# Data-dependent attention branch: handshake semaphores raised by one step on entry, with the loop waits renumbered to match

A Trainium2 kernel in raw Bass, reviewed for correctness before it was run.

## The reference

~~~python
import numpy as np
import jax
import jax.numpy as jnp
def _softmax(x, axis=-1):
    return jax.nn.softmax(x, axis=axis)
def _gelu(x):
    return jax.nn.gelu(x, approximate=True)
def _silu(x):
    return jax.nn.silu(x)
def _sigmoid(x):
    return jax.nn.sigmoid(x)
def _layernorm(x, axis=-1, eps=1e-05):
    m = jnp.mean(x, axis=axis, keepdims=True)
    v = jnp.var(x, axis=axis, keepdims=True)
    return (x - m) / jnp.sqrt(v + eps)
def _scatter_add(tgt, idx, src, axis=0):
    return tgt.at[idx].add(src)
def _segment_sum(src, seg, n):
    return jax.ops.segment_sum(src, seg, n)
kernel_name = 'mk_adj_preln_d2_adj_r2_83f32d'
def setup_inputs(seed: int=0):
    np.random.seed(seed)
    _w = jnp.asarray
    def _rec_inputs():
        import jax
        import jax.numpy as jnp
        _gk = jax.random.key(seed)
        x = 0.5 + 0.2887 * jax.random.normal(jax.random.fold_in(_gk, 1), (2048, 512), jnp.float32)
        _a = jax.random.bernoulli(jax.random.fold_in(_gk, 2), 0.000976562, (2048, 2048))
        _a = jnp.logical_or(_a, jnp.eye(2048, dtype=bool))
        _af = _a.astype(jnp.float32)
        _af = _af * jax.random.uniform(jax.random.fold_in(_gk, 3), (2048, 2048), jnp.float32, 0.05, 1)
        adj = _af
        return (x, adj)
    x, adj = _rec_inputs()
    def _L0_gnn_setup():
        import jax, jax.numpy as jnp
        import numpy as np
        NBITS = 4
        N_NODES = 4096
        IN_F = 512
        OUT_F = 512
        def _act_quant(x, alpha, b):
            n = float(2 ** b - 1)
            xd = x / alpha
            xc = jnp.minimum(xd, 1.0)
            xq = jnp.round(xc * n) / n
            return xq * alpha
        def _weight_quant(w, alpha, b):
            n = float(2 ** b - 1)
            wd = w / alpha
            wc = jnp.clip(wd, -1.0, 1.0)
            wq = jnp.round(jnp.abs(wc) * n) / n * jnp.sign(wc)
            return wq * alpha
        key = jax.random.key(seed)
        k1, k2, k3 = jax.random.split(key, 3)
        stdv = 1.0 / np.sqrt(OUT_F)
        inp = {'input': jax.random.uniform(k1, (N_NODES, IN_F), dtype=jnp.float32), 'adj': jax.random.uniform(k2, (N_NODES, N_NODES), dtype=jnp.float32), 'adj_scaling_factor': jnp.float32(2.0), 'weight': jax.random.uniform(k3, (IN_F, OUT_F), minval=-stdv, maxval=stdv, dtype=jnp.float32), 'wgt_alpha': jnp.float32(3.0), 'act_alpha': jnp.float32(1.0), 'act_alpha2': jnp.float32(1.0)}
        return inp
    _L0_gnn_all = _L0_gnn_setup()
    _L0_gnn_in = {k: v for k, v in _L0_gnn_all.items() if k in ('adj_scaling_factor', 'weight', 'wgt_alpha', 'act_alpha', 'act_alpha2')}
    del _L0_gnn_all
    def _L1_gnn_setup():
        import jax, jax.numpy as jnp
        import numpy as np
        N, H, E, HEADS = (1500, 512, 10000, 8)
        DK = H // HEADS
        key = jax.random.key(seed)
        k1, k2, k3, k4 = jax.random.split(key, 4)
        inst_feature = jax.random.normal(k1, (N, H), dtype=jnp.float32)
        rel_pair_index = jax.random.randint(k2, (E, 2), 0, N, dtype=jnp.int64)
        agg = jnp.zeros((N, N), dtype=jnp.float32)
        agg = agg.at[rel_pair_index[:, 0], rel_pair_index[:, 1]].set(1.0)
        agg = agg.at[jnp.arange(N), jnp.arange(N)].set(1.0)
        std = float(np.sqrt(2.0 / (H + DK)))
        Wq = jax.random.normal(k3, (H, H), dtype=jnp.float32) * std
        Wk = jax.random.normal(k4, (H, H), dtype=jnp.float32) * std
        bq = jnp.zeros((H,), dtype=jnp.float32)
        bk = jnp.zeros((H,), dtype=jnp.float32)
        return {'inst_feature': inst_feature, 'aggregator_matrix': agg, 'rel_pair_index': rel_pair_index, 'Wq': Wq, 'bq': bq, 'Wk': Wk, 'bk': bk}
    _L1_gnn_all = _L1_gnn_setup()
    _L1_gnn_in = {k: v for k, v in _L1_gnn_all.items() if k in ('rel_pair_index', 'Wq', 'bq', 'Wk', 'bk')}
    del _L1_gnn_all
    return {'x': x, 'adj': adj, 'L0_gnn_adj_scaling_factor': _L0_gnn_in['adj_scaling_factor'], 'L0_gnn_weight': _L0_gnn_in['weight'], 'L0_gnn_wgt_alpha': _L0_gnn_in['wgt_alpha'], 'L0_gnn_act_alpha': _L0_gnn_in['act_alpha'], 'L0_gnn_act_alpha2': _L0_gnn_in['act_alpha2'], 'L1_gnn_rel_pair_index': _L1_gnn_in['rel_pair_index'], 'L1_gnn_Wq': _L1_gnn_in['Wq'], 'L1_gnn_bq': _L1_gnn_in['bq'], 'L1_gnn_Wk': _L1_gnn_in['Wk'], 'L1_gnn_bk': _L1_gnn_in['bk']}
def reference(x, adj, L0_gnn_adj_scaling_factor, L0_gnn_weight, L0_gnn_wgt_alpha, L0_gnn_act_alpha, L0_gnn_act_alpha2, L1_gnn_rel_pair_index, L1_gnn_Wq, L1_gnn_bq, L1_gnn_Wk, L1_gnn_bk):
    import jax
    import jax.numpy as jnp
    def _L0_gnn_ref(input, adj, adj_scaling_factor, weight, wgt_alpha, act_alpha, act_alpha2):
        import jax, jax.numpy as jnp
        import numpy as np
        NBITS = 4
        N_NODES = 4096
        IN_F = 512
        OUT_F = 512
        def _act_quant(x, alpha, b):
            n = float(2 ** b - 1)
            xd = x / alpha
            xc = jnp.minimum(xd, 1.0)
            xq = jnp.round(xc * n) / n
            return xq * alpha
        def _weight_quant(w, alpha, b):
            n = float(2 ** b - 1)
            wd = w / alpha
            wc = jnp.clip(wd, -1.0, 1.0)
            wq = jnp.round(jnp.abs(wc) * n) / n * jnp.sign(wc)
            return wq * alpha
        bit = NBITS
        wb = bit - 1
        mean = jax.lax.stop_gradient(jnp.mean(weight))
        std = jax.lax.stop_gradient(jnp.std(weight, ddof=1))
        w_norm = (weight - mean) / std
        weight_q = _weight_quant(w_norm, wgt_alpha, wb)
        x = _act_quant(input, act_alpha, bit)
        wgt_delta = wgt_alpha / (2 ** (bit - 1) - 1)
        act_delta = act_alpha / (2 ** bit - 1)
        support = jnp.matmul(x / act_delta, weight_q / wgt_delta)
        support = support * act_delta * wgt_delta
        support = jax.nn.relu(support)
        support_q = _act_quant(support, act_alpha2, bit)
        support_delta = act_alpha2 / (2 ** bit - 1)
        output = jnp.matmul(adj / adj_scaling_factor, support_q / support_delta)
        return output * adj_scaling_factor * support_delta
    def _L1_gnn_ref(inst_feature, aggregator_matrix, rel_pair_index, Wq, bq, Wk, bk):
        import jax, jax.numpy as jnp
        import numpy as np
        N, H, E, HEADS = (1500, 512, 10000, 8)
        DK = H // HEADS
        n = inst_feature.shape[0]
        sub = rel_pair_index[:, 0]
        obj = rel_pair_index[:, 1]
        q = (inst_feature[sub] @ Wq.T + bq).reshape(-1, HEADS, DK)
        k = (inst_feature[obj] @ Wk.T + bk).reshape(-1, HEADS, DK)
        att = ((q * k).sum(-1) / np.sqrt(DK)).T.astype(inst_feature.dtype)
        scores = jnp.zeros((HEADS, n, n), dtype=inst_feature.dtype)
        scores = scores.at[:, sub, obj].set(att)
        mask = (1.0 - aggregator_matrix).astype(bool)
        scores = jnp.where(mask[None], -jnp.inf, scores)
        di = jnp.arange(n)
        scores = scores.at[:, di, di].set(1e-07)
        attn = jax.nn.softmax(scores, axis=2)
        aggregator_factor = attn.sum(axis=0) / HEADS
        return aggregator_factor @ inst_feature
    h = jnp.maximum(_layernorm(x, axis=-1), 0.0)
    x = x + _L0_gnn_ref(h, adj, L0_gnn_adj_scaling_factor, L0_gnn_weight, L0_gnn_wgt_alpha, L0_gnn_act_alpha, L0_gnn_act_alpha2)
    h = jnp.maximum(_layernorm(x, axis=-1), 0.0)
    x = x + _L1_gnn_ref(h, adj, L1_gnn_rel_pair_index, L1_gnn_Wq, L1_gnn_bq, L1_gnn_Wk, L1_gnn_bk)
    return x
_drawn_inputs = setup_inputs
def setup_inputs(seed=0):
    import zlib
    import numpy as np
    out = dict(_drawn_inputs(seed))
    spreads = {'L1_gnn_bq': (0.0, 0.1), 'L1_gnn_bk': (0.0, 0.1)}
    factors = {}
    for name, (base, spread) in spreads.items():
        noise = np.random.default_rng([zlib.crc32(name.encode()), seed]).standard_normal(out[name].shape)
        drawn = base * np.exp(spread * noise) if base else spread * noise
        out[name] = jnp.asarray(drawn.astype(out[name].dtype))
    for name, factor in factors.items():
        out[name] = (out[name] * factor).astype(out[name].dtype)
    return out
~~~

## The kernel before

This version passed the check below.

~~~python
from contextlib import ExitStack
import concourse.bass as bass
from concourse import mybir
ALU = mybir.AluOpType
ACT = mybir.ActivationFunctionType
AX_X = mybir.AxisListType.X
F32 = mybir.dt.float32
F32R = mybir.dt.float32r
BF16 = mybir.dt.bfloat16
I32 = mybir.dt.int32
P = 128
EPS = 1e-5
ROUND = 1.5 * 2.0**23
ACT_LEVELS = 15.0
WGT_LEVELS = 7.0
S_SCALE, S_WA, S_AA, S_AA2 = range(4)
C_RWA, C_RAA, C_RAA2, C_RSC, C_QIN, C_SUP0, C_SUP, C_OUT0, C_OUT = range(9)
def gnn_kernel(nc, x, adj, adj_t, adj_diag, weight, scalars, pairs, wq_t, bq, wk_t, bk, is_pair, out):
    N, D = x.shape
    T = N // P
    KD = D // P
    GT = 4
    G = T // GT
    CHUNK = T * P
    NE = pairs.shape[0]
    EP = next(p for p in range(P, 0, -1) if NE % p == 0)
    EC = NE // EP
    HEADS = 8
    DK = D // HEADS
    RAW = 3
    PARTS = 3
    ctx = ExitStack()
    with ctx:
        def sb(name, shape, dt):
            return ctx.enter_context(nc.sbuf_tensor(name, shape, dt))
        def ps(name, shape, dt):
            return ctx.enter_context(nc.psum_tensor(name, shape, dt))
        def align(at):
            return (at + 31) // 32 * 32
        def over(name, shape, dt, at):
            return nc.alloc_sbuf_tensor_at(name, shape, dt, offset=at)
        def sem(name):
            return ctx.enter_context(nc.semaphore(name))
        x_sb = sb("x_sb", [P, T, D], F32)
        sup_at = align(nc.sbuf_base)
        sup = sb("sup", [P, T, D], F32R)
        h2 = sb("h2", [P, T, D], F32)
        raw = sb("raw", [P, RAW, CHUNK], F32)
        parts_at = align(nc.sbuf_base)
        hi = sb("hi", [P, PARTS, CHUNK], F32R)
        lo = sb("lo", [P, PARTS, CHUNK], F32R)
        is_one_at = align(nc.sbuf_base)
        is_one = sb("is_one", [P, CHUNK], BF16)
        w_sb = sb("w_sb", [P, KD, D], F32)
        w_q = sb("w_q", [P, KD, D], BF16)
        relu_x = sb("relu_x", [P, 2, D], F32)
        h_q = sb("h_q", [P, 2, D], BF16)
        h_qT = sb("h_qT", [P, 2, D], BF16)
        z_sup = sb("z_sup", [P, 2, D], F32)
        out_sb = sb("out_sb", [P, 3, D], F32)
        ident = sb("ident", [P, P], BF16)
        ones = sb("ones", [P, P], F32)
        sc = sb("sc", [P, 4], F32)
        cn = sb("cn", [P, 9], F32)
        diag = sb("diag", [P, T], F32)
        diag_is = sb("diag_is", [P, T], BF16)
        ones_in = sb("ones_in", [P, T + 1], F32)
        ones_row = sb("ones_row", [P, 2], F32)
        flag = sb("flag", [P, 1], I32)
        w_st = sb("w_st", [P, KD, 6], F32)
        w_mv = sb("w_mv", [P, 2], F32)
        w_sm = sb("w_sm", [P, 8], F32)
        st = sb("st", [P, T, 6], F32)
        mv = sb("mv", [P, T, 2], F32)
        ve = sb("ve", [P, T], F32)
        sd = sb("sd", [P, T], F32)
        rs = sb("rs", [P, T], F32)
        nt = sb("nt", [P, T], F32)
        nm = sb("nm", [P, T], F32)
        row = 4 * N
        kT = over("kT", [P, KD, N], F32, sup_at)
        qT = over("qT", [P, KD, N], F32, parts_at)
        wqT_sb = over("wqT_sb", [P, KD, D], F32, parts_at + 4 * row)
        wkT_sb = over("wkT_sb", [P, KD, D], F32, parts_at + 5 * row)
        on_diag = over("on_diag", [P, N], F32, parts_at + 4 * row)
        attn_T = over("attn_T", [P, N], F32, parts_at + 5 * row)
        iota = over("iota", [P, N], mybir.dt.int16, is_one_at)
        attn = w_sb[:, :, :].rearrange("p k d -> p (k d)")
        ident32 = sb("ident32", [P, P], F32)
        bias_q = sb("bias_q", [P, KD], F32)
        bias_k = sb("bias_k", [P, KD], F32)
        pair_sb = over("pair_sb", [P, EC, 2], I32, parts_at)
        pair_at = over("pair_at", [P, EC], I32, parts_at + row)
        row_id = sb("row_id", [P, 1], F32)
        soft = sb("soft", [P, 4], F32)
        acc = [ps(f"acc{b}", [P, D], F32) for b in range(8)]
        ps_S = [acc[6], acc[7]]
        psT = [acc[4][:, :].bitcast(BF16)[:, 0:D], acc[5][:, :].bitcast(BF16)[:, 0:D]]
        x_in = [sem(f"x_in{g}") for g in range(G)]
        w_in = sem("w_in")
        sc_in = sem("sc_in")
        diag_in = sem("diag_in")
        adj_in = [sem(f"adj_in{b}") for b in range(RAW)]
        const_ready = sem("const_ready")
        ident_zero = sem("ident_zero")
        dve_chain = sem("dve_chain")
        w_sum = sem("w_sum")
        w_tot = sem("w_tot")
        w_var = sem("w_var")
        w_sd = sem("w_sd")
        wq_ready = sem("wq_ready")
        var_ready = sem("var_ready")
        sd_ready = sem("sd_ready")
        norm_ready = sem("norm_ready")
        relu_ready = sem("relu_ready")
        hq_ready = sem("hq_ready")
        hqT_in_psum = sem("hqT_in_psum")
        hqT_ready = sem("hqT_ready")
        sup_in_psum = sem("sup_in_psum")
        z_ready = sem("z_ready")
        sup_ready = sem("sup_ready")
        hi_ready = sem("hi_ready")
        lo_ready = sem("lo_ready")
        first_lo_ready = sem("first_lo_ready")
        ones_counted = sem("ones_counted")
        chunk_used = sem("chunk_used")
        acc_done = sem("acc_done")
        x1_ready = sem("x1_ready")
        h2_ready = sem("h2_ready")
        out_ready = sem("out_ready")
        out_stored = [sem(f"out_stored{b}") for b in range(3)]
        row_counted = sem("row_counted")
        flag_sum = sem("flag_sum")
        flag_ready = sem("flag_ready")
        first_stored = sem("first_stored")
        g_chain = sem("g_chain")
        g_zeroed = sem("g_zeroed")
        g_iota = sem("g_iota")
        g_pairs_zero = sem("g_pairs_zero")
        g_pairs_in = sem("g_pairs_in")
        g_pair_at = sem("g_pair_at")
        g_scattered = sem("g_scattered")
        g_weights_in = sem("g_weights_in")
        g_h_staged = sem("g_h_staged")
        g_hT_in_psum = sem("g_hT_in_psum")
        g_hT_ready = sem("g_hT_ready")
        g_projected = sem("g_projected")
        g_qk_ready = sem("g_qk_ready")
        g_rows_in = sem("g_rows_in")
        g_q_staged = sem("g_q_staged")
        g_scores = sem("g_scores")
        g_scores_read = sem("g_scores_read")
        g_max_ready = sem("g_max_ready")
        g_exp_ready = sem("g_exp_ready")
        g_attn_ready = sem("g_attn_ready")
        g_attnT_in_psum = sem("g_attnT_in_psum")
        g_attnT_ready = sem("g_attnT_ready")
        g_out_in_psum = sem("g_out_in_psum")
        g_out_ready = sem("g_out_ready")
        g_out_stored = sem("g_out_stored")
        first_ln = [(g * GT, GT) for g in range(G)]
        second_ln = [(0, GT)] + [(t, 1) for t in range(GT, T)]
        def wait_part_free(eng, k):
            if PARTS <= k < PARTS + GT - 1:
                eng.wait_ge(chunk_used, k - PARTS + 1)
            elif k >= PARTS:
                eng.wait_ge(acc_done, k - PARTS + 1)
        def wait_lo(eng, k):
            if k < GT:
                eng.wait_ge(first_lo_ready, k + 1)
            else:
                eng.wait_ge(lo_ready, k - GT + 1)
        def ln_no(t, layer):
            if layer == 0:
                return t // GT + 1
            return G + 1 + max(0, t - GT + 1)
        block = ctx.enter_context(nc.Block())
        def general(eng):
            eng.wait_ge(flag_ready, 1)
            return eng.If(eng.value_load(flag[0:1, 0:1]) > 0)
        @block.sync
        def _(sp):
            def load_x(g):
                sp.dma_start(x_sb[:, g * GT:(g + 1) * GT, :],
                             x[g * GT * P:(g + 1) * GT * P, :].rearrange("(t p) d -> p t d", p=P)).then_inc(x_in[g], 16)
            def load_adj(k):
                if k >= RAW:
                    sp.wait_ge(hi_ready, k - RAW + 1)
                    wait_lo(sp, k - RAW)
                    sp.wait_ge(ones_counted, k - RAW + 1)
                sp.dma_start(raw[:, k % RAW, :], adj_t[k]).then_inc(adj_in[k % RAW], 16)
            def store(t):
                sp.wait_ge(out_ready, t + 1)
                sp.dma_start(out[t * P:(t + 1) * P, :], out_sb[:, t % 3, :]).then_inc(out_stored[t % 3], 16)
            sp.dma_start(sc[:, :], scalars.partition_broadcast(P)).then_inc(sc_in, 16)
            load_x(0)
            sp.dma_start(w_sb[:, :, :], weight.rearrange("(k p) d -> p k d", p=P)).then_inc(w_in, 16)
            load_adj(0)
            load_x(1)
            load_adj(1)
            load_x(2)
            load_adj(2)
            load_x(3)
            sp.dma_start(diag[:, :], adj_diag).then_inc(diag_in, 16)
            for k in range(3, GT + 5):
                load_adj(k)
            for s in range(GT, T + 1):
                if s + 5 < T:
                    load_adj(s + 5)
                for t in (range(GT) if s == GT else [s - 1]):
                    store(t)
            for b in range(3):
                sp.wait_ge(out_stored[b], 16 * ((T - 1 - b) // 3 + 1))
            with general(sp):
                sp.sem_inc(first_stored, 1)
                sp.dma_start(wqT_sb[:, :, :], wq_t.rearrange("(k p) o -> p k o", p=P)).then_inc(g_weights_in, 16)
                sp.dma_start(wkT_sb[:, :, :], wk_t.rearrange("(k p) o -> p k o", p=P)).then_inc(g_weights_in, 16)
                sp.dma_start(bias_q[:, :], bq).then_inc(g_weights_in, 16)
                sp.dma_start(bias_k[:, :], bk).then_inc(g_weights_in, 16)
                sp.dma_start(pair_sb[0:EP, :, :], pairs.rearrange("(p c) s -> p c s", p=EP)).then_inc(g_pairs_in, 16)
                sp.wait_ge(g_zeroed, 1)
                with sp.Fori(0, T) as t:
                    sp.dma_start(is_pair[bass.ds(t * P, P), :], raw[:, 0, :]).then_inc(g_pairs_zero, 16)
                sp.wait_ge(g_scattered, 16 * EC)
                with sp.Fori(0, T) as t:
                    sp.wait_ge(g_attn_ready, t)
                    sp.dma_start(raw[:, 0, :], is_pair[bass.ds(t * P, P), :]).then_inc(g_rows_in, 16)
                    sp.dma_start(raw[:, 1, :], adj[bass.ds(t * P, P), :]).then_inc(g_rows_in, 16)
                    sp.wait_ge(g_out_ready, t + 1)
                    sp.dma_start(out[bass.ds(t * P, P), :], out_sb[:, 0, :]).then_inc(g_out_stored, 16)
                sp.wait_ge(g_out_stored, 16 * T)
        @block.scalar
        def _(act):
            def split_hi(k):
                act.wait_ge(adj_in[k % RAW], 16 * (k // RAW + 1))
                wait_part_free(act, k)
                nc.scalar.activation(hi[:, k % PARTS, :], raw[:, k % RAW, :], ACT.Copy).then_inc(hi_ready, 1)
            def sqrt_var(n, a, m):
                act.wait_ge(var_ready, n)
                nc.scalar.activation(sd[:, a:a + m], ve[:, a:a + m], ACT.Sqrt).then_inc(sd_ready, 1)
            def relu1(j):
                act.wait_ge(norm_ready, ln_no(j, 0))
                if j >= 2:
                    act.wait_ge(hq_ready, j - 1)
                nc.scalar.activation(relu_x[:, j % 2, :], x_sb[:, j, :], ACT.Relu,
                                     bias=nm[:, j:j + 1]).then_inc(relu_ready, 1)
            def copy_T(j):
                act.wait_ge(hqT_in_psum, j + 1)
                if j >= 2:
                    act.wait_ge(sup_in_psum, j - 1)
                nc.scalar.activation(h_qT[:, j % 2, :], psT[j % 2], ACT.Copy).then_inc(hqT_ready, 1)
            def relu_sup(j):
                act.wait_ge(sup_in_psum, j + 1)
                if j >= 2:
                    act.wait_ge(sup_ready, j - 1)
                nc.scalar.activation(z_sup[:, j % 2, :], ps_S[j % 2][:, :], ACT.Relu,
                                     scale=cn[:, C_SUP:C_SUP + 1]).then_inc(z_ready, 1)
            def relu2(t):
                act.wait_ge(norm_ready, ln_no(t, 1))
                nc.scalar.activation(h2[:, t, :], x_sb[:, t, :], ACT.Relu, bias=nm[:, t:t + 1],
                                     scale=rs[:, t:t + 1]).then_inc(h2_ready, 1)
            sqrt_var(1, 0, GT)
            act.wait_ge(w_var, 1)
            nc.scalar.activation(w_sm[:, 4:5], w_sm[:, 3:4], ACT.Sqrt).then_inc(w_sd, 1)
            for j in range(T + 2):
                if j < T:
                    relu1(j)
                if j % GT == 0 and j < T:
                    split_hi(j // GT)
                if 1 <= j <= T:
                    copy_T(j - 1)
                if j >= 2:
                    relu_sup(j - 2)
                if j % GT == 2 and j // GT + 1 < G:
                    g = j // GT + 1
                    sqrt_var(g + 1, g * GT, GT)
            split_hi(GT)
            split_hi(GT + 1)
            for s in range(GT, T + 1):
                n = G + 1 + s - GT
                a, m = second_ln[s - GT]
                sqrt_var(n, a, m)
                if s + 2 < T:
                    split_hi(s + 2)
                for t in range(a, a + m):
                    relu2(t)
            with general(act):
                act.wait_ge(first_stored, 1)
                act.wait_ge(g_weights_in, 64)
                with act.Fori(0, T) as t:
                    act.wait_ge(g_projected, t + 1)
                    for o in range(KD):
                        nc.scalar.activation(qT[:, o, bass.ds(t * P, P)], acc[1][:, o * P:(o + 1) * P], ACT.Identity,
                                             bias=bias_q[:, o:o + 1])
                        ins = nc.scalar.activation(kT[:, o, bass.ds(t * P, P)], acc[2][:, o * P:(o + 1) * P],
                                                   ACT.Identity, bias=bias_k[:, o:o + 1])
                    ins.then_inc(g_qk_ready, 1)
                with act.Fori(0, T) as t:
                    for h in range(HEADS):
                        act.wait_ge(g_max_ready, t * HEADS + (h + 1))
                        nc.scalar.activation(raw[:, 2, :], raw[:, 2, :], ACT.Exp, bias=soft[:, 1:2],
                                             accum_out=soft[:, 2:3]).then_inc(g_exp_ready, 1)
                    act.wait_ge(g_attnT_in_psum, t + 1)
                    act.wait_ge(g_out_in_psum, t)
                    for b in range(KD):
                        ins = nc.scalar.activation(attn_T[:, b * D:(b + 1) * D], acc[b][:, :], ACT.Copy)
                    ins.then_inc(g_attnT_ready, 1)
        @block.gpsimd
        def _(pool):
            nc.gpsimd.memset(ident[:, :], 0.0).then_inc(ident_zero, 1)
            nc.gpsimd.memset(ones[:, :], 1.0).then_inc(const_ready, 1)
            pool.wait_ge(ident_zero, 1)
            nc.gpsimd.affine_select(out=ident[:, :], in_=ident[:, :], compare_op=ALU.not_equal, fill=1.0,
                                    base=0, pattern=[[-1, P]], channel_multiplier=1).then_inc(const_ready, 1)
            def split_lo(k):
                pool.wait_ge(adj_in[k % RAW], 16 * (k // RAW + 1))
                pool.wait_ge(hi_ready, k + 1)
                nc.gpsimd.tensor_tensor(lo[:, k % PARTS, :], raw[:, k % RAW, :], hi[:, k % PARTS, :].bitcast(F32),
                                        ALU.subtract).then_inc(first_lo_ready, 1)
            for k in range(GT):
                split_lo(k)
            for t in range(T):
                pool.wait_ge(h2_ready, t + 1)
                if t >= 3:
                    pool.wait_ge(out_stored[t % 3], 16 * (t // 3))
                nc.gpsimd.tensor_tensor(out_sb[:, t % 3, :], x_sb[:, t, :], h2[:, t, :], ALU.add).then_inc(out_ready, 1)
            with general(pool):
                pool.wait_ge(first_stored, 1)
                nc.gpsimd.memset(raw[:, 0, :], 0.0).then_inc(g_zeroed, 1)
                nc.gpsimd.iota(iota[:, :], pattern=[[1, N]], base=0, channel_multiplier=0,
                               allow_small_or_imprecise_dtypes=True).then_inc(g_iota, 1)
                nc.gpsimd.memset(ident32[:, :], 0.0).then_inc(g_iota, 1)
                nc.gpsimd.iota(row_id[:, :], pattern=[[0, 1]], base=-P, channel_multiplier=1,
                               allow_small_or_imprecise_dtypes=True).then_inc(g_iota, 1)
                pool.wait_ge(g_iota, 3)
                nc.gpsimd.affine_select(out=ident32[:, :], in_=ident32[:, :], compare_op=ALU.not_equal, fill=1.0,
                                        base=0, pattern=[[-1, P]], channel_multiplier=1).then_inc(g_iota, 1)
                pool.wait_ge(g_pairs_zero, 16 * T)
                pool.wait_ge(g_pair_at, 1)
                table = is_pair.rearrange("n (m a) -> (n m) a", a=1)
                for c in range(EC):
                    if c:
                        pool.wait_ge(g_scattered, 16 * c)
                    nc.gpsimd.indirect_dma_start(
                        table, bass.IndirectOffsetOnAxis(ap=pair_at[0:EP, c:c + 1], axis=0), ones[0:EP, 0:1], None,
                    ).then_inc(g_scattered, 16)
        STEPS = 8 + 4 * HEADS - 1
        MASKED = 3e38
        DIAGONAL = 1e-7
        def general_vector(dve):
            dve.wait_ge(first_stored, 1)
            dve.wait_ge(g_pairs_in, 16)
            nc.vector.scalar_tensor_tensor(pair_at[0:EP, :], pair_sb[0:EP, :, 0], float(N), pair_sb[0:EP, :, 1],
                                           ALU.mult, ALU.add).then_inc(g_pair_at, 1)
            dve.wait_ge(g_scattered, 16 * EC)
            with dve.Fori(0, T) as t:
                dve.wait_ge(g_projected, t)
                nc.vector.tensor_copy(relu_x[:, 0, :], h2[:, t, :]).then_inc(g_h_staged, 1)
                dve.wait_ge(g_hT_in_psum, t + 1)
                nc.vector.tensor_copy(z_sup[:, 0, :], acc[0][:, :]).then_inc(g_hT_ready, 1)
            dve.wait_ge(g_qk_ready, T)
            dve.wait_ge(g_iota, 4)
            with dve.Fori(0, T) as t:
                done = [0]
                def chain(ins):
                    done[0] += 1
                    ins.then_inc(g_chain, 1)
                    dve.wait_ge(g_chain, t * STEPS + done[0])
                dve.wait_ge(g_scores, t * HEADS)
                nc.vector.tensor_copy(relu_x[:, 1, :].rearrange("p (k i) -> p k i", k=KD),
                                      qT[:, :, bass.ds(t * P, P)]).then_inc(g_q_staged, 1)
                chain(nc.vector.tensor_scalar(row_id[:, :], row_id[:, :], float(P), None, ALU.add))
                chain(nc.vector.tensor_scalar(on_diag[:, :], iota[:, :], row_id[:, 0:1], None, ALU.is_equal))
                dve.wait_ge(g_rows_in, t * 32 + 32)
                chain(nc.vector.tensor_scalar(raw[:, 1, :], raw[:, 1, :], 1.0, None, ALU.is_equal))
                dve.wait_ge(g_attnT_in_psum, t)
                chain(nc.vector.tensor_tensor(attn, raw[:, 1, :], on_diag[:, :], ALU.max))
                chain(nc.vector.tensor_tensor(raw[:, 1, :], attn, on_diag[:, :], ALU.subtract))
                chain(nc.vector.tensor_tensor(raw[:, 0, :], raw[:, 0, :], raw[:, 1, :], ALU.mult))
                chain(nc.vector.tensor_scalar(raw[:, 1, :], attn, -1.0, MASKED, ALU.add, ALU.mult))
                chain(nc.vector.scalar_tensor_tensor(raw[:, 1, :], on_diag[:, :], DIAGONAL, raw[:, 1, :], ALU.mult, ALU.add))
                for h in range(HEADS):
                    dve.wait_ge(g_scores, t * HEADS + (h + 1))
                    for b in range(KD):
                        ins = nc.vector.scalar_tensor_tensor(raw[:, 2, b * D:(b + 1) * D], acc[4 * (h % 2) + b][:, :],
                                                             DK**-0.5, raw[:, 0, b * D:(b + 1) * D], ALU.mult, ALU.mult)
                    ins.then_inc(g_scores_read, 1)
                    dve.wait_ge(g_scores_read, t * HEADS + (h + 1))
                    chain(nc.vector.tensor_tensor(raw[:, 2, :], raw[:, 2, :], raw[:, 1, :], ALU.add))
                    chain(nc.vector.reduce_max(soft[:, 0:1], raw[:, 2, :], AX_X))
                    nc.vector.tensor_scalar(soft[:, 1:2], soft[:, 0:1], -1.0, None, ALU.mult).then_inc(g_max_ready, 1)
                    dve.wait_ge(g_exp_ready, t * HEADS + (h + 1))
                    chain(nc.vector.reciprocal(soft[:, 3:4], soft[:, 2:3]))
                    if h == 0:
                        ins = nc.vector.tensor_scalar(attn, raw[:, 2, :], soft[:, 3:4], None, ALU.mult)
                    else:
                        ins = nc.vector.scalar_tensor_tensor(attn, raw[:, 2, :], soft[:, 3:4], attn, ALU.mult, ALU.add)
                    if h < HEADS - 1:
                        chain(ins)
                ins.then_inc(g_attn_ready, 1)
                dve.wait_ge(g_out_in_psum, t + 1)
                dve.wait_ge(g_out_stored, t * 16)
                nc.vector.scalar_tensor_tensor(out_sb[:, 0, :], acc[4][:, :], 1.0 / HEADS, x_sb[:, t, :],
                                               ALU.mult, ALU.add).then_inc(g_out_ready, 1)
                assert done[0] == STEPS
        @block.vector
        def _(dve):
            done = [0]
            def chain(ins):
                done[0] += 1
                ins.then_inc(dve_chain, 1)
                dve.wait_ge(dve_chain, done[0])
            def cc(i):
                return cn[:, i:i + 1]
            def scs(i):
                return sc[:, i:i + 1]
            def constants():
                dve.wait_ge(sc_in, 16)
                chain(nc.vector.reciprocal(cc(C_RWA), scs(S_WA)))
                chain(nc.vector.reciprocal(cc(C_RAA), scs(S_AA)))
                chain(nc.vector.reciprocal(cc(C_RAA2), scs(S_AA2)))
                chain(nc.vector.reciprocal(cc(C_RSC), scs(S_SCALE)))
                chain(nc.vector.tensor_scalar(cc(C_QIN), cc(C_RAA), ACT_LEVELS, None, ALU.mult))
                chain(nc.vector.scalar_tensor_tensor(cc(C_SUP0), scs(S_AA), 1.0 / WGT_LEVELS, scs(S_WA), ALU.mult, ALU.mult))
                chain(nc.vector.tensor_tensor(cc(C_SUP), cc(C_SUP0), cc(C_RAA2), ALU.mult))
                chain(nc.vector.tensor_tensor(cc(C_OUT0), cc(C_RSC), scs(S_SCALE), ALU.mult))
                chain(nc.vector.scalar_tensor_tensor(cc(C_OUT), cc(C_OUT0), 1.0 / ACT_LEVELS, scs(S_AA2), ALU.mult, ALU.mult))
            def newton(r, v, t):
                chain(nc.vector.tensor_tensor(t, r, r, ALU.mult))
                chain(nc.vector.scalar_tensor_tensor(t, t, -0.5, v, ALU.mult, ALU.mult))
                return nc.vector.scalar_tensor_tensor(r, t, 1.5, r, ALU.add, ALU.mult)
            def stats(a, m):
                for t in range(a, a + m):
                    ins = nc.vector.bn_stats(st[:, t, :], x_sb[:, t, :])
                chain(ins)
                for t in range(a, a + m):
                    ins = nc.vector.bn_aggr(mv[:, t, :], st[:, t, :])
                chain(ins)
                nc.vector.tensor_scalar(ve[:, a:a + m], mv[:, a:a + m, 1], EPS, None, ALU.add).then_inc(var_ready, 1)
            def norm(n, a, m, layer):
                dve.wait_ge(sd_ready, n)
                dve.wait_ge(var_ready, n)
                chain(nc.vector.reciprocal(rs[:, a:a + m], sd[:, a:a + m]))
                chain(newton(rs[:, a:a + m], ve[:, a:a + m], nt[:, a:a + m]))
                if layer == 0:
                    chain(nc.vector.tensor_scalar(rs[:, a:a + m], rs[:, a:a + m], cc(C_QIN), None, ALU.mult))
                    nc.vector.tensor_scalar(nm[:, a:a + m], mv[:, a:a + m, 0], -1.0, None, ALU.mult).then_inc(norm_ready, 1)
                else:
                    nc.vector.scalar_tensor_tensor(nm[:, a:a + m], mv[:, a:a + m, 0], -1.0, rs[:, a:a + m],
                                                   ALU.mult, ALU.mult).then_inc(norm_ready, 1)
            def quant_h(j):
                dve.wait_ge(relu_ready, j + 1)
                if j >= 2:
                    dve.wait_ge(hqT_in_psum, j - 1)
                chain(nc.vector.tensor_scalar(relu_x[:, j % 2, :], relu_x[:, j % 2, :], rs[:, j:j + 1], ACT_LEVELS,
                                              ALU.mult, ALU.min))
                nc.vector.tensor_scalar(h_q[:, j % 2, :], relu_x[:, j % 2, :], ROUND, -ROUND,
                                        ALU.add, ALU.add).then_inc(hq_ready, 1)
            def quant_sup(j):
                dve.wait_ge(z_ready, j + 1)
                chain(nc.vector.tensor_scalar(z_sup[:, j % 2, :], z_sup[:, j % 2, :], ACT_LEVELS, ROUND,
                                              ALU.min, ALU.add))
                nc.vector.tensor_scalar(sup[:, j, :], z_sup[:, j % 2, :], -ROUND, None, ALU.add).then_inc(sup_ready, 1)
            def count_ones(k):
                dve.wait_ge(adj_in[k % RAW], 16 * (k // RAW + 1))
                if k:
                    dve.wait_ge(ones_counted, k)
                nc.vector.tensor_scalar(is_one[:, :], raw[:, k % RAW, :], 1.0, 0.0, ALU.is_equal, ALU.add,
                                        accum_out=ones_in[:, k:k + 1]).then_inc(ones_counted, 1)
            def split_lo(k):
                dve.wait_ge(hi_ready, k + 1)
                nc.vector.tensor_tensor(lo[:, k % PARTS, :], raw[:, k % RAW, :], hi[:, k % PARTS, :].bitcast(F32),
                                        ALU.subtract).then_inc(lo_ready, 1)
            constants()
            dve.wait_ge(x_in[0], 16)
            stats(0, GT)
            dve.wait_ge(w_in, 16)
            for k in range(KD):
                ins = nc.vector.bn_stats(w_st[:, k, :], w_sb[:, k, :])
            chain(ins)
            nc.vector.bn_aggr(w_mv[:, :], w_st[:, :, :].rearrange("p k s -> p (k s)")).then_inc(w_sum, 1)
            norm(1, 0, GT, 0)
            W = D * D
            dve.wait_ge(w_tot, 1)
            chain(nc.vector.tensor_scalar(w_sm[:, 0:1], ps_S[0][:, 0:1], 1.0 / P, None, ALU.mult))
            chain(nc.vector.tensor_tensor(w_sm[:, 1:2], w_mv[:, 0:1], w_sm[:, 0:1], ALU.subtract))
            chain(nc.vector.tensor_tensor(w_sm[:, 1:2], w_sm[:, 1:2], w_sm[:, 1:2], ALU.mult))
            nc.vector.tensor_tensor(w_sm[:, 2:3], w_sm[:, 1:2], w_mv[:, 1:2], ALU.add).then_inc(w_sum, 1)
            dve.wait_ge(w_tot, 2)
            nc.vector.tensor_scalar(w_sm[:, 3:4], ps_S[1][:, 0:1], W / (W - 1.0) / P, None, ALU.mult).then_inc(w_var, 1)
            dve.wait_ge(w_sd, 1)
            chain(nc.vector.reciprocal(w_sm[:, 5:6], w_sm[:, 4:5]))
            chain(newton(w_sm[:, 5:6], w_sm[:, 3:4], w_sm[:, 6:7]))
            chain(nc.vector.scalar_tensor_tensor(w_sm[:, 7:8], w_sm[:, 5:6], WGT_LEVELS, cc(C_RWA), ALU.mult, ALU.mult))
            for k in range(KD):
                chain(nc.vector.tensor_scalar(w_sb[:, k, :], w_sb[:, k, :], w_sm[:, 0:1], w_sm[:, 7:8],
                                              ALU.subtract, ALU.mult))
                chain(nc.vector.tensor_scalar(w_sb[:, k, :], w_sb[:, k, :], WGT_LEVELS, -WGT_LEVELS, ALU.min, ALU.max))
                nc.vector.tensor_scalar(w_q[:, k, :], w_sb[:, k, :], ROUND, -ROUND, ALU.add, ALU.add).then_inc(wq_ready, 1)
                if k == 0:
                    quant_h(0)
                if k == 2:
                    quant_h(1)
            for j in range(2, T + 3):
                if j < T:
                    quant_h(j)
                if 3 <= j:
                    quant_sup(j - 3)
                if j % GT == 1 and j // GT + 1 < G:
                    g = j // GT + 1
                    dve.wait_ge(x_in[g], 16)
                    stats(g * GT, GT)
                if j == 2:
                    dve.wait_ge(x_in[1], 16)
                    stats(GT, GT)
                if j % GT == 3 and j // GT + 1 < G:
                    g = j // GT + 1
                    norm(g + 1, g * GT, GT, 0)
                if j % GT == 2 and j < T:
                    count_ones(j // GT)
            count_ones(GT)
            split_lo(GT)
            count_ones(GT + 1)
            split_lo(GT + 1)
            dve.wait_ge(diag_in, 16)
            nc.vector.tensor_scalar(diag_is[:, :], diag[:, :], 1.0, 0.0, ALU.is_equal, ALU.add,
                                    accum_out=ones_in[:, T:T + 1]).then_inc(ones_counted, 1)
            for s in range(GT, T + 1):
                a, m = second_ln[s - GT]
                for t in range(a, a + m):
                    dve.wait_ge(acc_done, t + 1)
                    nc.vector.scalar_tensor_tensor(x_sb[:, t, :], acc[t % 8][:, :], cc(C_OUT), x_sb[:, t, :],
                                                   ALU.mult, ALU.add).then_inc(x1_ready, 1)
                dve.wait_ge(x1_ready, a + m)
                stats(a, m)
                if s + 2 < T:
                    count_ones(s + 2)
                norm(G + 1 + s - GT, a, m, 1)
                if s + 2 < T:
                    split_lo(s + 2)
                if s + 2 == T:
                    dve.wait_ge(ones_counted, T + 1)
                    chain(nc.vector.reduce_sum(ones_row[:, 0:1], ones_in[:, 0:T], AX_X))
                    nc.vector.tensor_tensor(ones_row[:, 1:2], ones_row[:, 0:1], ones_in[:, T:T + 1],
                                            ALU.subtract).then_inc(row_counted, 1)
                if s + 1 == T:
                    dve.wait_ge(flag_sum, 1)
                    nc.vector.tensor_copy(flag[:, :], acc[0][:, 0:1]).then_inc(flag_ready, 1)
            with general(dve):
                general_vector(dve)
        @block.tensor
        def _(pe):
            def transposes(j):
                pe.wait_ge(hq_ready, j + 1)
                if j >= 2:
                    pe.wait_ge(hqT_ready, j - 1)
                for k in range(KD):
                    ins = nc.tensor.transpose(psT[j % 2][:, k * P:(k + 1) * P], h_q[:, j % 2, k * P:(k + 1) * P], ident[:, :])
                ins.then_inc(hqT_in_psum, 1)
            def support(j):
                pe.wait_ge(hqT_ready, j + 1)
                if j == 0:
                    pe.wait_ge(w_var, 1)
                if j >= 2:
                    pe.wait_ge(z_ready, j - 1)
                for k in range(KD):
                    if j == 0:
                        pe.wait_ge(wq_ready, k + 1)
                    ins = nc.tensor.matmul(ps_S[j % 2][:, :], h_qT[:, j % 2, k * P:(k + 1) * P], w_q[:, k, :],
                                           start=(k == 0), stop=(k == KD - 1))
                ins.then_inc(sup_in_psum, 1)
            def part(ring, slot, at):
                return ring[:, slot, at * P:(at + 1) * P]
            def aggregate_first(j):
                k = j // GT
                pe.wait_ge(sup_ready, j + 1)
                if j % GT == 0:
                    pe.wait_ge(hi_ready, k + 1)
                    wait_lo(pe, k)
                for t in range(GT):
                    at = (j % GT) * GT + t
                    nc.tensor.matmul(acc[t][:, :], part(hi, k % PARTS, at), sup[:, j, :], start=(j == 0), stop=False)
                    ins = nc.tensor.matmul(acc[t][:, :], part(lo, k % PARTS, at), sup[:, j, :], start=False, stop=(j == T - 1))
                    if j == T - 1:
                        ins.then_inc(acc_done, 1)
                if j % GT == GT - 1 and j < T - 1:
                    ins.then_inc(chunk_used, 1)
            def aggregate(t):
                k = t
                pe.wait_ge(hi_ready, k + 1)
                wait_lo(pe, k)
                if t >= 8:
                    pe.wait_ge(x1_ready, t - 8 + 1)
                for j in range(T):
                    nc.tensor.matmul(acc[t % 8][:, :], part(hi, k % PARTS, j), sup[:, j, :], start=(j == 0), stop=False)
                    ins = nc.tensor.matmul(acc[t % 8][:, :], part(lo, k % PARTS, j), sup[:, j, :], start=False, stop=(j == T - 1))
                ins.then_inc(acc_done, 1)
            pe.wait_ge(const_ready, 2)
            pe.wait_ge(w_sum, 1)
            nc.tensor.matmul(ps_S[0][:, 0:1], ones[:, :], w_mv[:, 0:1], start=True, stop=True).then_inc(w_tot, 1)
            pe.wait_ge(w_sum, 2)
            nc.tensor.matmul(ps_S[1][:, 0:1], ones[:, :], w_sm[:, 2:3], start=True, stop=True).then_inc(w_tot, 1)
            for j in range(T + 4):
                if j < T:
                    transposes(j)
                if 1 <= j <= T:
                    support(j - 1)
                if j >= 4:
                    aggregate_first(j - 4)
            for t in range(GT, T):
                if t == T - 1:
                    pe.wait_ge(row_counted, 1)
                    pe.wait_ge(x1_ready, 9)
                    nc.tensor.matmul(acc[0][:, 0:1], ones[:, :], ones_row[:, 1:2], start=True, stop=True).then_inc(flag_sum, 1)
                aggregate(t)
            with general(pe):
                pe.wait_ge(first_stored, 1)
                pe.wait_ge(g_iota, 4)
                pe.wait_ge(g_weights_in, 64)
                with pe.Fori(0, T) as t:
                    pe.wait_ge(g_h_staged, t + 1)
                    pe.wait_ge(g_hT_ready, t)
                    for k in range(KD):
                        ins = nc.tensor.transpose(acc[0][:, k * P:(k + 1) * P], relu_x[:, 0, k * P:(k + 1) * P], ident32[:, :])
                    ins.then_inc(g_hT_in_psum, 1)
                    pe.wait_ge(g_hT_ready, t + 1)
                    pe.wait_ge(g_qk_ready, t)
                    for bank, w in ((acc[1], wqT_sb), (acc[2], wkT_sb)):
                        for o in range(KD):
                            for k in range(KD):
                                ins = nc.tensor.matmul(bank[:, o * P:(o + 1) * P], w[:, k, o * P:(o + 1) * P],
                                                       z_sup[:, 0, k * P:(k + 1) * P], start=(k == 0), stop=(k == KD - 1))
                    ins.then_inc(g_projected, 1)
                pe.wait_ge(g_qk_ready, T)
                with pe.Fori(0, T) as t:
                    pe.wait_ge(g_q_staged, t + 1)
                    pe.wait_ge(g_out_ready, t)
                    for h in range(HEADS):
                        if h >= 2:
                            pe.wait_ge(g_scores_read, t * HEADS + (h - 1))
                        lane = slice(DK * (h % 2), DK * (h % 2) + DK)
                        for b in range(KD):
                            ins = nc.tensor.matmul(acc[4 * (h % 2) + b][:, :], relu_x[lane, 1, (h // 2) * P:(h // 2 + 1) * P],
                                                   kT[lane, h // 2, b * D:(b + 1) * D], start=True, stop=True)
                        ins.then_inc(g_scores, 1)
                    pe.wait_ge(g_attn_ready, t + 1)
                    for j in range(T):
                        ins = nc.tensor.transpose(acc[j // 4][:, (j % 4) * P:(j % 4 + 1) * P], attn[:, j * P:(j + 1) * P],
                                                  ident32[:, :])
                    ins.then_inc(g_attnT_in_psum, 1)
                    pe.wait_ge(g_attnT_ready, t + 1)
                    for j in range(T):
                        ins = nc.tensor.matmul(acc[4][:, :], attn_T[:, j * P:(j + 1) * P], h2[:, j, :],
                                               start=(j == 0), stop=(j == T - 1))
                    ins.then_inc(g_out_in_psum, 1)
def kernel(x, adj, L0_gnn_adj_scaling_factor, L0_gnn_weight, L0_gnn_wgt_alpha, L0_gnn_act_alpha, L0_gnn_act_alpha2,
           L1_gnn_rel_pair_index, L1_gnn_Wq, L1_gnn_bq, L1_gnn_Wk, L1_gnn_bk):
    import numpy as np
    import concourse.bacc as bacc
    from concourse.bass_utils import run_bass_kernel_spmd
    x, adj = np.asarray(x), np.asarray(adj)
    N, D = x.shape
    T, GT = N // P, 4
    blocks = adj.reshape(T, P, T, P).transpose(0, 3, 2, 1)
    first = blocks[:GT].reshape(GT, P, T // GT, GT, P).transpose(2, 1, 3, 0, 4).reshape(T // GT, P, T * P)
    adj_t = np.ascontiguousarray(np.concatenate([first, blocks[GT:].reshape(T - GT, P, T * P)]))
    arrays = {
        "x": np.ascontiguousarray(x),
        "adj": np.ascontiguousarray(adj),
        "adj_t": adj_t,
        "adj_diag": np.ascontiguousarray(np.diagonal(adj).reshape(T, P).T),
        "weight": np.ascontiguousarray(L0_gnn_weight),
        "scalars": np.stack([np.asarray(v) for v in (L0_gnn_adj_scaling_factor, L0_gnn_wgt_alpha,
                                                     L0_gnn_act_alpha, L0_gnn_act_alpha2)]),
        "pairs": np.ascontiguousarray(L1_gnn_rel_pair_index),
        "wq_t": np.ascontiguousarray(np.asarray(L1_gnn_Wq).T),
        "bq": np.ascontiguousarray(np.asarray(L1_gnn_bq).reshape(D // P, P).T),
        "wk_t": np.ascontiguousarray(np.asarray(L1_gnn_Wk).T),
        "bk": np.ascontiguousarray(np.asarray(L1_gnn_bk).reshape(D // P, P).T),
    }
    nc = bacc.Bacc("TRN2", target_bir_lowering=False, num_devices=1)
    args = [nc.dram_tensor(n, a.shape, mybir.dt.from_np(a.dtype), kind="ExternalInput").ap() for n, a in arrays.items()]
    out = nc.dram_tensor("out", x.shape, F32, kind="ExternalOutput").ap()
    is_pair = nc.dram_tensor("is_pair", (N, N), F32, kind="Internal").ap()
    gnn_kernel(nc, *args, is_pair, out)
    r = run_bass_kernel_spmd(nc, [arrays], core_ids=[0])
    return r.results[0]["out"]
~~~

## The change

The general branch, entered only when `flag` is positive, runs hardware loops whose waits guard reuse of buffers by the previous trip, so on trip 0 several of them asked for a count of zero. The change lets the engine that owns each such semaphore raise it one step on entry, through `one_ahead`. Every wait on those semaphores moves up by the same step, so each wait names a positive count while the order of work stays as it was.

~~~diff
--- before.py
+++ after.py
@@ -177,8 +177,11 @@
         block = ctx.enter_context(nc.Block())
         def general(eng):
             eng.wait_ge(flag_ready, 1)
             return eng.If(eng.value_load(flag[0:1, 0:1]) > 0)
+        def one_ahead(eng, *sems):
+            for s, step in sems:
+                eng.sem_inc(s, step)
         @block.sync
         def _(sp):
             def load_x(g):
                 sp.dma_start(x_sb[:, g * GT:(g + 1) * GT, :],
@@ -211,8 +214,9 @@
                     store(t)
             for b in range(3):
                 sp.wait_ge(out_stored[b], 16 * ((T - 1 - b) // 3 + 1))
             with general(sp):
+                one_ahead(sp, (g_out_stored, 16))
                 sp.sem_inc(first_stored, 1)
                 sp.dma_start(wqT_sb[:, :, :], wq_t.rearrange("(k p) o -> p k o", p=P)).then_inc(g_weights_in, 16)
                 sp.dma_start(wkT_sb[:, :, :], wk_t.rearrange("(k p) o -> p k o", p=P)).then_inc(g_weights_in, 16)
                 sp.dma_start(bias_q[:, :], bq).then_inc(g_weights_in, 16)
@@ -222,14 +226,14 @@
                 with sp.Fori(0, T) as t:
                     sp.dma_start(is_pair[bass.ds(t * P, P), :], raw[:, 0, :]).then_inc(g_pairs_zero, 16)
                 sp.wait_ge(g_scattered, 16 * EC)
                 with sp.Fori(0, T) as t:
-                    sp.wait_ge(g_attn_ready, t)
+                    sp.wait_ge(g_attn_ready, t + 1)
                     sp.dma_start(raw[:, 0, :], is_pair[bass.ds(t * P, P), :]).then_inc(g_rows_in, 16)
                     sp.dma_start(raw[:, 1, :], adj[bass.ds(t * P, P), :]).then_inc(g_rows_in, 16)
-                    sp.wait_ge(g_out_ready, t + 1)
+                    sp.wait_ge(g_out_ready, t + 2)
                     sp.dma_start(out[bass.ds(t * P, P), :], out_sb[:, 0, :]).then_inc(g_out_stored, 16)
-                sp.wait_ge(g_out_stored, 16 * T)
+                sp.wait_ge(g_out_stored, 16 * T + 16)
         @block.scalar
         def _(act):
             def split_hi(k):
                 act.wait_ge(adj_in[k % RAW], 16 * (k // RAW + 1))
@@ -284,12 +288,13 @@
                     split_hi(s + 2)
                 for t in range(a, a + m):
                     relu2(t)
             with general(act):
+                one_ahead(act, (g_qk_ready, 1))
                 act.wait_ge(first_stored, 1)
                 act.wait_ge(g_weights_in, 64)
                 with act.Fori(0, T) as t:
-                    act.wait_ge(g_projected, t + 1)
+                    act.wait_ge(g_projected, t + 2)
                     for o in range(KD):
                         nc.scalar.activation(qT[:, o, bass.ds(t * P, P)], acc[1][:, o * P:(o + 1) * P], ACT.Identity,
                                              bias=bias_q[:, o:o + 1])
                         ins = nc.scalar.activation(kT[:, o, bass.ds(t * P, P)], acc[2][:, o * P:(o + 1) * P],
@@ -299,10 +304,10 @@
                     for h in range(HEADS):
                         act.wait_ge(g_max_ready, t * HEADS + (h + 1))
                         nc.scalar.activation(raw[:, 2, :], raw[:, 2, :], ACT.Exp, bias=soft[:, 1:2],
                                              accum_out=soft[:, 2:3]).then_inc(g_exp_ready, 1)
-                    act.wait_ge(g_attnT_in_psum, t + 1)
-                    act.wait_ge(g_out_in_psum, t)
+                    act.wait_ge(g_attnT_in_psum, t + 2)
+                    act.wait_ge(g_out_in_psum, t + 1)
                     for b in range(KD):
                         ins = nc.scalar.activation(attn_T[:, b * D:(b + 1) * D], acc[b][:, :], ACT.Copy)
                     ins.then_inc(g_attnT_ready, 1)
         @block.gpsimd
@@ -347,41 +352,42 @@
         STEPS = 8 + 4 * HEADS - 1
         MASKED = 3e38
         DIAGONAL = 1e-7
         def general_vector(dve):
+            one_ahead(dve, (g_hT_ready, 1), (g_attn_ready, 1), (g_out_ready, 1))
             dve.wait_ge(first_stored, 1)
             dve.wait_ge(g_pairs_in, 16)
             nc.vector.scalar_tensor_tensor(pair_at[0:EP, :], pair_sb[0:EP, :, 0], float(N), pair_sb[0:EP, :, 1],
                                            ALU.mult, ALU.add).then_inc(g_pair_at, 1)
             dve.wait_ge(g_scattered, 16 * EC)
             with dve.Fori(0, T) as t:
-                dve.wait_ge(g_projected, t)
+                dve.wait_ge(g_projected, t + 1)
                 nc.vector.tensor_copy(relu_x[:, 0, :], h2[:, t, :]).then_inc(g_h_staged, 1)
                 dve.wait_ge(g_hT_in_psum, t + 1)
                 nc.vector.tensor_copy(z_sup[:, 0, :], acc[0][:, :]).then_inc(g_hT_ready, 1)
-            dve.wait_ge(g_qk_ready, T)
+            dve.wait_ge(g_qk_ready, T + 1)
             dve.wait_ge(g_iota, 4)
             with dve.Fori(0, T) as t:
                 done = [0]
                 def chain(ins):
                     done[0] += 1
                     ins.then_inc(g_chain, 1)
                     dve.wait_ge(g_chain, t * STEPS + done[0])
-                dve.wait_ge(g_scores, t * HEADS)
+                dve.wait_ge(g_scores, t * HEADS + 1)
                 nc.vector.tensor_copy(relu_x[:, 1, :].rearrange("p (k i) -> p k i", k=KD),
                                       qT[:, :, bass.ds(t * P, P)]).then_inc(g_q_staged, 1)
                 chain(nc.vector.tensor_scalar(row_id[:, :], row_id[:, :], float(P), None, ALU.add))
                 chain(nc.vector.tensor_scalar(on_diag[:, :], iota[:, :], row_id[:, 0:1], None, ALU.is_equal))
                 dve.wait_ge(g_rows_in, t * 32 + 32)
                 chain(nc.vector.tensor_scalar(raw[:, 1, :], raw[:, 1, :], 1.0, None, ALU.is_equal))
-                dve.wait_ge(g_attnT_in_psum, t)
+                dve.wait_ge(g_attnT_in_psum, t + 1)
                 chain(nc.vector.tensor_tensor(attn, raw[:, 1, :], on_diag[:, :], ALU.max))
                 chain(nc.vector.tensor_tensor(raw[:, 1, :], attn, on_diag[:, :], ALU.subtract))
                 chain(nc.vector.tensor_tensor(raw[:, 0, :], raw[:, 0, :], raw[:, 1, :], ALU.mult))
                 chain(nc.vector.tensor_scalar(raw[:, 1, :], attn, -1.0, MASKED, ALU.add, ALU.mult))
                 chain(nc.vector.scalar_tensor_tensor(raw[:, 1, :], on_diag[:, :], DIAGONAL, raw[:, 1, :], ALU.mult, ALU.add))
                 for h in range(HEADS):
-                    dve.wait_ge(g_scores, t * HEADS + (h + 1))
+                    dve.wait_ge(g_scores, t * HEADS + (h + 2))
                     for b in range(KD):
                         ins = nc.vector.scalar_tensor_tensor(raw[:, 2, b * D:(b + 1) * D], acc[4 * (h % 2) + b][:, :],
                                                              DK**-0.5, raw[:, 0, b * D:(b + 1) * D], ALU.mult, ALU.mult)
                     ins.then_inc(g_scores_read, 1)
@@ -397,10 +403,10 @@
                         ins = nc.vector.scalar_tensor_tensor(attn, raw[:, 2, :], soft[:, 3:4], attn, ALU.mult, ALU.add)
                     if h < HEADS - 1:
                         chain(ins)
                 ins.then_inc(g_attn_ready, 1)
-                dve.wait_ge(g_out_in_psum, t + 1)
-                dve.wait_ge(g_out_stored, t * 16)
+                dve.wait_ge(g_out_in_psum, t + 2)
+                dve.wait_ge(g_out_stored, t * 16 + 16)
                 nc.vector.scalar_tensor_tensor(out_sb[:, 0, :], acc[4][:, :], 1.0 / HEADS, x_sb[:, t, :],
                                                ALU.mult, ALU.add).then_inc(g_out_ready, 1)
                 assert done[0] == STEPS
         @block.vector
@@ -613,38 +619,39 @@
                     pe.wait_ge(x1_ready, 9)
                     nc.tensor.matmul(acc[0][:, 0:1], ones[:, :], ones_row[:, 1:2], start=True, stop=True).then_inc(flag_sum, 1)
                 aggregate(t)
             with general(pe):
+                one_ahead(pe, (g_projected, 1), (g_scores, 1), (g_attnT_in_psum, 1), (g_out_in_psum, 1))
                 pe.wait_ge(first_stored, 1)
                 pe.wait_ge(g_iota, 4)
                 pe.wait_ge(g_weights_in, 64)
                 with pe.Fori(0, T) as t:
                     pe.wait_ge(g_h_staged, t + 1)
-                    pe.wait_ge(g_hT_ready, t)
+                    pe.wait_ge(g_hT_ready, t + 1)
                     for k in range(KD):
                         ins = nc.tensor.transpose(acc[0][:, k * P:(k + 1) * P], relu_x[:, 0, k * P:(k + 1) * P], ident32[:, :])
                     ins.then_inc(g_hT_in_psum, 1)
-                    pe.wait_ge(g_hT_ready, t + 1)
-                    pe.wait_ge(g_qk_ready, t)
+                    pe.wait_ge(g_hT_ready, t + 2)
+                    pe.wait_ge(g_qk_ready, t + 1)
                     for bank, w in ((acc[1], wqT_sb), (acc[2], wkT_sb)):
                         for o in range(KD):
                             for k in range(KD):
                                 ins = nc.tensor.matmul(bank[:, o * P:(o + 1) * P], w[:, k, o * P:(o + 1) * P],
                                                        z_sup[:, 0, k * P:(k + 1) * P], start=(k == 0), stop=(k == KD - 1))
                     ins.then_inc(g_projected, 1)
-                pe.wait_ge(g_qk_ready, T)
+                pe.wait_ge(g_qk_ready, T + 1)
                 with pe.Fori(0, T) as t:
                     pe.wait_ge(g_q_staged, t + 1)
-                    pe.wait_ge(g_out_ready, t)
+                    pe.wait_ge(g_out_ready, t + 1)
                     for h in range(HEADS):
                         if h >= 2:
                             pe.wait_ge(g_scores_read, t * HEADS + (h - 1))
                         lane = slice(DK * (h % 2), DK * (h % 2) + DK)
                         for b in range(KD):
                             ins = nc.tensor.matmul(acc[4 * (h % 2) + b][:, :], relu_x[lane, 1, (h // 2) * P:(h // 2 + 1) * P],
                                                    kT[lane, h // 2, b * D:(b + 1) * D], start=True, stop=True)
                         ins.then_inc(g_scores, 1)
-                    pe.wait_ge(g_attn_ready, t + 1)
+                    pe.wait_ge(g_attn_ready, t + 2)
                     for j in range(T):
                         ins = nc.tensor.transpose(acc[j // 4][:, (j % 4) * P:(j % 4 + 1) * P], attn[:, j * P:(j + 1) * P],
                                                   ident32[:, :])
                     ins.then_inc(g_attnT_in_psum, 1)
~~~

## The check

The check is the build for the chip, then a run in the instruction-level simulator with its race detector on. The run must end, and the outputs must be finite and agree with the reference within bounds. The ways it can end:

A. it passes
B. a data race: two accesses to the same memory (SBUF, PSUM or DRAM) that nothing orders, a PSUM bank conflict among them
C. a semaphore race: a wait that different increments can meet, or an increment or clear that is not ordered with a wait and can change what the wait sees
D. deadlock or hang: instructions wait on each other for ever, whether the build finds the cycle, the simulator stops, or the run times out
E. NaN or inf turns up in an output or on the way
F. wrong values: finite, but they differ from the reference by more than the check allows
G. a read of memory that was never written or still holds another tile's data, or an access out of bounds
H. the build refuses the kernel: no space, an operand or instruction that the hardware rules do not allow, or a check of the builder such as low-precision accumulation
I. the chip stops the program with an error

## The review, before the run

**What must hold.** Nine semaphores get a primer. Each needs exactly one primer, and every wait on it must move by that step. A wait left behind would pass one step early and could race. A wait moved without a primer would hang on trip 0 or the last trip. T = 16, HEADS = 8.

**Counts, one by one.**
- `g_qk_ready`: act primes 1 and adds 16, reaching 17. PE waits `t + 1` and `T + 1`, DVE waits `T + 1`. All moved.
- `g_projected`: PE primes and reaches 17. Act waits `t + 2` (last 17), DVE waits `t + 1`.
- `g_hT_ready`: DVE primes and reaches 17. PE waits `t + 1` before the transposes and `t + 2` after them.
- `g_scores`: PE primes, 1 + 128 = 129. DVE waits `t * HEADS + 1` and `t * HEADS + (h + 2)`, last 120 + 9 = 129.
- `g_attnT_in_psum`: reaches 17. Act waits `t + 2`, DVE waits `t + 1`.
- `g_out_in_psum`: reaches 17. Act waits `t + 1`, DVE waits `t + 2`.
- `g_attn_ready`: DVE primes. SP waits `t + 1`, PE waits `t + 2`.
- `g_out_ready`: DVE primes. SP waits `t + 2`, PE waits `t + 1`.
- `g_out_stored`: SP primes 16, then 16 stores of 16, reaching 272. DVE waits `t * 16 + 16`, and SP ends on `16 * T + 16` = 272.

The unprimed ones (`g_h_staged`, `g_hT_in_psum`, `g_q_staged`, `g_scores_read`, `g_attnT_ready`, `g_max_ready`, `g_exp_ready`, `g_rows_in`, `g_chain`) keep their old waits, and none of those is zero. `g_scores_read` is waited on only for `h >= 2`, so its least value is 1.

**Deadlock.** Every primer precedes its engine's first wait inside the branch, so no primer depends on another engine beyond `flag_ready`. On trip 0 of the second loop, SP passes `g_attn_ready >= 1`, loads the rows, and DVE gets 32. PE passes `g_out_ready >= 1`, `g_scores` becomes 2, and DVE asks for 2. The chain then runs as before.

**Semaphore order.** Eight primed semaphores have one incrementing engine, and the primer comes earlier in its program. `g_out_stored` mixes an SP `sem_inc` with DMA completions. The first store follows `sp.wait_ge(g_out_ready, t + 2)`, which needs DVE's trip-0 result, and that comes after DVE's wait for 16. Only the primer can meet that wait. Later stores are separated by the same handshake.

**Buffer reuse.** Effective thresholds are unchanged, so these remain guarded:
- `relu_x[:, 0, :]` by `g_projected`, and `z_sup[:, 0, :]` through the `g_projected` wait at the head of DVE's trip;
- `acc[1]` and `acc[2]` by `g_qk_ready`, and `attn_T` by `g_out_in_psum`;
- `attn` by `g_attnT_in_psum`, `raw[:, 0:2, :]` by `g_attn_ready`, and `out_sb[:, 0, :]` by `g_out_stored`;
- - score banks 0–3 and 4–7 by `g_scores_read` within a trip, with `acc[4]` also held by `g_out_ready`.

**Is the branch entered?** `flag` counts off-diagonal entries equal to 1.0. The adjacency is zero or uniform on [0.05, 1), with about 6,000 nonzeros, so the count should be zero. The body is then built but skipped, and no primer runs. The fast path is untouched.

**Build.** `sem_inc` was already used in this branch by SP. The new uses extend it to other engines and to step 16. Shapes, dtypes, allocations, arithmetic and initialisation do not change. Loop expressions such as `t + 2` have the same form as existing ones.

**Least trust.** `one_ahead(sp, (g_out_stored, 16))`. The Trainium skill's "DMA: Bandwidth & Descriptors" advises a dedicated DMA semaphore that is zero at its first DMA use, and this one holds 16. The arithmetic remains in multiples of 16 and the order is closed, so only a strict builder or simulator rule would object.

Chances: A 87%, B 2%, C 4%, D 2%, E 0.5%, F 1%, G 0.5%, H 2.5%, I 0.5%.
Forecast: A

## The result

The version passed the check.

## Which parts matter

Each of these was run through the same check:

- the change without its part at lines 288 to 304 (from `act.wait_ge(first_stored, 1)`) of the kernel before: passed the check
- the change without its part at lines 401 to 622 (from `dve.wait_ge(g_out_in_psum, t + 1)`) of the kernel before: passed the check
- the change without its part at lines 626 to 646 (from `pe.wait_ge(g_hT_ready, t + 1)`) of the kernel before: passed the check

## Why

**What decides the result.** Every changed wait and every primer sits inside `with general(...)`, which compares `flag` with zero. The flag counts entries equal to 1.0 minus those on the diagonal. Nonzero entries of the adjacency are drawn uniformly from 0.05 to 1, so the count should be zero and the branch skipped.

The three runs with a part left out confirm this. Each would break the general branch if its body ran, yet each passed.

- **Without lines 288 to 304.** ACT no longer primes `g_qk_ready`, so it ends at 16. PE still has `pe.wait_ge(g_qk_ready, T + 1)` after its first loop and DVE has the same wait, both asking for 17. With the branch entered, both would wait for ever.
- **Without lines 401 to 622.** PE's four primers are gone, along with two DVE renumberings and one of PE's. In code order, DVE stands at the head of trip 0 of its first loop at `dve.wait_ge(g_projected, t + 1)`, before it adds to `g_h_staged`. PE stands at `pe.wait_ge(g_h_staged, t + 1)`, before it adds to `g_projected`. DVE waits for PE and PE waits for DVE.
- **Without lines 626 to 646.** The wait before the projections falls back to `pe.wait_ge(g_hT_ready, t + 1)`, the count already met before the transposes. Nothing then orders the matmuls' reads of `z_sup` after DVE's copy into it. `pe.wait_ge(g_attn_ready, t + 1)` would be met on trip 0 by the primer alone, so PE could transpose `attn` before DVE finishes it.

A run that executed the body could not have passed in all three forms. The check therefore built the branch and skipped it.

**What the pass does show.** The build accepts `eng.sem_inc(s, step)` on SP, ACT, DVE and PE, with a step of 16 on a semaphore that DMAs also raise. The path outside the branch has no changed instruction (only the definition of `one_ahead` is added there), so its order and arithmetic are those of the version that passed before.

**What rests on counting alone.** In the full change the nine semaphores agree on paper. `g_qk_ready`, `g_projected`, `g_hT_ready`, `g_attn_ready`, `g_out_ready`, `g_attnT_in_psum` and `g_out_in_psum` each hold 1 plus 16 trips, which is 17, the last value asked of any of them. `g_scores` ends at 1 + 16 × 8 = 129, and the last wait is 15 × 8 + 9 = 129. `g_out_stored` ends at 16 + 256 = 272, the value in `16 * T + 16`. Each wait keeps its old distance from the work it guards.

A single slip would break this. Had `t * HEADS + (h + 2)` stayed at `(h + 1)`, the primer would let DVE read a score bank one head early.

**What is not settled.** No run shown executes the renumbered loops with an off-diagonal 1.0 in `adj`. Whether they end, are free of races and give right values there is not run. The earlier version's pass used the same check, so it is no evidence for its loops either.

## On a chip

On inputs like these the chip should skip the same branch, since the code decides it from `flag`; that is not run. If the branch is entered, `g_out_stored` already holds 16 at its first DMA, while the Trainium skill's "DMA: Bandwidth & Descriptors" asks that a DMA semaphore be 0 at first DMA use. Nothing shown tests that on a chip.

## The review in hindsight

The forecast was right, and its counts for all nine semaphores stand up to a second count. The step that decides the result is the one under "Is the branch entered?": "The body is then built but skipped, and no primer runs." The three runs with a part left out bear it out, since forms that would hang or race still passed.

One aside is wrong: DVE waits on `g_scores_read` for every head, not only for `h >= 2`, though the least value asked is still 1. The main flaw is one of weight. That step stands near the end, after long sections on counts and deadlock, as if the check would test them. For this check the renumbering could have been wrong almost anywhere in the branch without a failure. The review did not say so, and it did not say that a pass would leave the renumbering untested.

The place named for least trust, `one_ahead(sp, (g_out_stored, 16))`, was sound as a question about the builder, which accepted it. As a question about execution, the check never put it, because the branch was skipped.

## What to carry to other kernels

Before counting semaphores in a conditional block, work out from the inputs whether the check enters it; if it does not, a pass shows that the block builds and says nothing of how it runs. When a handshake semaphore is raised by a step on entry, move every wait on it by the same step, in every engine, and compare the last wait with the final count; for a semaphore that DMAs raise, note too that the Trainium skill's "DMA: Bandwidth & Descriptors" asks that it be 0 at first DMA use. If versions that leave out a part of such a renumbering, and by count must hang when the code runs, also pass, the check is not executing that code, and an input that takes the branch is needed to test it.
